# A change to a kernel

A Trainium2 kernel in raw Bass for eight cores. Each change is traced through the code before it is run; then its result is given, and at the end why.

## The inputs

From the reference program:

~~~python
kernel_name = 'mk_seq_preln_d1_jaxref_1024_b08b44'
~~~

The reference program's inputs, by name, type and shape, before any split over the cores:

~~~text
L0_attn_x: float32 [8, 2048, 1024]
L0_attn_Wq: float32 [1024, 1024]
L0_attn_Wk: float32 [1024, 1024]
L0_attn_Wv: float32 [1024, 1024]
L0_attn_Wo: float32 [1024, 1024]
L0_ffn_g1: float32 [1024]
L0_ffn_Wq: float32 [1024, 1024]
L0_ffn_Wdkv: float32 [1024, 512]
L0_ffn_Wuk: float32 [512, 1024]
L0_ffn_Wuv: float32 [512, 1024]
L0_ffn_Wo: float32 [1024, 1024]
L0_ffn_g2: float32 [1024]
L0_ffn_gate_w: float32 [1024, 8]
L0_ffn_w1: float32 [8, 1024, 2048]
L0_ffn_w2: float32 [8, 2048, 1024]
~~~

## The kernel

This version passes the check below. Parts that the changes do not touch are left out, as marked.

~~~python
import numpy as np
from contextlib import ExitStack
import concourse.bass as bass
import concourse.mybir as mybir
from concourse.bass import broadcast_tensor_aps
from concourse.bass_utils import run_bass_kernel_spmd
F32 = mybir.dt.float32
BF16 = mybir.dt.bfloat16
AF = mybir.ActivationFunctionType
ALU = mybir.AluOpType
AX = mybir.AxisListType
I32 = mybir.dt.int32
U32 = mybir.dt.uint32
Row = bass.IndirectOffsetOnAxis
S, D, H, DH, LAT, NE, ED = 2048, 1024, 16, 64, 512, 8, 2048
NT = S // 128
KD = D // 128
KL = LAT // 128
KH = ED // 128
NB, NA = 39, 20
BLOCK = [i // 2 if i % 2 == 0 else NB - 1 - i // 2 for i in range(NB)]
ORDER = [0, 7, 1, 6, 2, 5, 3, 4]
SKIP = 1 << 20
EPS_LN, EPS_PF, EPS_RMS = 1e-5, 1e-6, 1e-6
SEMS = (
    "dX0", "dX1", "dX2", "dX3", "dX4", "dX5", "dX6", "dX7", "dX8", "dX9", "dX10", "dX11", "dX12", "dX13", "dX14", "dX15",
    "dWk", "dWv", "dWq", "dG1", "dG2", "dGw", "dWdkv", "dWo", "dWq2", "dWuk", "dWuv", "dWo2", "dPad",
    "dCast0", "dCast7", "dCastA", "dCastB", "dYs", "dYr0", "dYr1", "dYr2", "dYr3", "dOut0", "dOut1", "dZ0", "dZ1", "dZg0", "dZg1", "dZg2", "dZg3",
    "dFirst0", "dFirst1", "dFirst2", "dFirst3", "dW1A0", "dW1A1", "dW1B0", "dW1B1", "dW2A0", "dW2A1", "dW2B0", "dW2B1", "dY",
    "v_cst", "v_pad", "v_bn", "v_st", "v_norm", "v_tr", "v_kf", "v_bd0", "v_kvb", "v_qb", "v_qf", "v_rc", "v_r", "v_qs", "v_res",
    "v_pj", "v_on", "v_orc", "v_or", "v_ti", "v_ln2", "v_y", "v_z", "v_logit", "v_rt", "v_oh", "v_gd", "v_pos", "v_bld", "v_sel", "v_meta", "v_tab",
    "v_ev", "v_ysc", "v_qp", "v_sg",
    "a_r", "a_kexp", "a_v", "a_qexp", "a_den", "a_norm", "a_pj", "a_exp", "a_ss", "a_row", "a_z", "a_gx", "a_silu",
    "g_idn", "g_ep", "g_rstd", "g_sel", "g_lc", "g_ln2", "g_ws", "g_vone", "g_mask", "g_sel2", "g_ini", "g_rc", "g_zc", "g_zr", "g_res", "g_nb",
    "t_tr", "t_k", "t_v", "t_kvacc", "t_qg", "t_den", "t_rb", "t_wo", "t_pj", "t_sc", "t_av", "t_wo2",
    "t_ti", "t_logit", "t_rank", "t_cnt", "t_xt", "t_hid", "t_ye",
)
def build():
    nc = bass.Bass("TRN2", target_bir_lowering=False)
    xin = nc.dram_tensor("x", [S, D], F32, kind="ExternalInput").ap()
    out = nc.dram_tensor("out", [S + 128, D], F32, kind="ExternalOutput").ap()
    yd = nc.dram_tensor("yd", [S, D], F32).ap()
    zd = nc.dram_tensor("zd", [S + 128, D], BF16).ap()
    wb1 = nc.dram_tensor("wb1", [NE * 128, KD * ED], BF16).ap()
    wb2 = nc.dram_tensor("wb2", [NE * 128, KH * D], BF16).ap()
# ... lines 46 to 52 left out
    ]:
        wd[name] = nc.dram_tensor(name, shape, F32, kind="ExternalInput").ap()
    accT = nc.alloc_sbuf_tensor("accT", [128, NT * 1024], F32).ap()
    N1 = nc.alloc_sbuf_tensor("N1", [128, 16384], BF16).ap()
    N2 = nc.alloc_sbuf_tensor("N2", [128, 16384], BF16).ap()
    N3 = nc.alloc_sbuf_tensor("N3", [128, 16384], BF16).ap()
    A4 = nc.alloc_sbuf_tensor("A4", [128, 8192], BF16).ap()
    WSb = nc.alloc_sbuf_tensor("WSb", [128, 4096], BF16).ap()
    stg = nc.alloc_sbuf_tensor("stg", [128, 4096], BF16).ap()
    PTb = nc.alloc_sbuf_tensor("PTb", [128, 2048], BF16).ap()
    scrF = nc.alloc_sbuf_tensor("scrF", [128, 1024], F32).ap()
    g2b = nc.alloc_sbuf_tensor("g2b", [128, 1024], BF16).ap()
    g1k = nc.alloc_sbuf_tensor("g1k", [128, 8], F32).ap()
    gwb = nc.alloc_sbuf_tensor("gwb", [128, 64], BF16).ap()
    idn = nc.alloc_sbuf_tensor("idn", [128, 128], BF16).ap()
    cOnes = nc.alloc_sbuf_tensor("cOnes", [128, 128], BF16).ap()
    neg = nc.alloc_sbuf_tensor("neg", [128, 128], BF16).ap()
    cIni = nc.alloc_sbuf_tensor("cIni", [128, 1], F32).ap()
    gts = nc.alloc_sbuf_tensor("gts", [128, 128], F32).ap()
    cst = nc.alloc_sbuf_tensor("cst", [128, 8], F32).ap()
    mv1 = nc.alloc_sbuf_tensor("mv1", [128, 32], F32).ap()
    mv2 = nc.alloc_sbuf_tensor("mv2", [128, 32], F32).ap()
    rs1 = nc.alloc_sbuf_tensor("rs1", [128, 16], F32).ap()
    rs2 = nc.alloc_sbuf_tensor("rs2", [128, 32], F32).ap()
    nb2 = nc.alloc_sbuf_tensor("nb2", [128, 16], F32).ap()
    nb1 = nc.alloc_sbuf_tensor("nb1", [128, 4], F32).ap()
    slotT = nc.alloc_sbuf_tensor("slotT", [128, 640], BF16).ap()
    bst = nc.alloc_sbuf_tensor("bst", [128, 24], F32).ap()
    sm1 = nc.alloc_sbuf_tensor("sm1", [128, 16], F32).ap()
    CONSTS = [EPS_LN, EPS_RMS, 0.0, 1.0, -1.0, -0.5, -0.5, EPS_PF]
# ... lines 83 to 85 left out
    PSQ = nc.alloc_psum_tensor("PSQ", [128, 2048], F32).ap()
    PO0 = nc.alloc_psum_tensor("PO0", [128, 1024], F32).ap()
    PO1 = nc.alloc_psum_tensor("PO1", [128, 1024], F32).ap()
    QB = [PSQ[:, i * 512:(i + 1) * 512] for i in range(4)]
    PO = [PO0, PO1]
    PS4, PS5, PS7 = PO0[:, 0:512], PO0[:, 512:1024], PO1[:, 512:1024]
    PST, PS7b = PO1[:, 0:512].bitcast(BF16), PO1[:, 512:1024].bitcast(BF16)
    SB = [PS4, PS5]
    XB = [PST, PS7b]
    DB = [PS4, PS5, PS7]
# ... lines 96 to 116 left out
    OT = stg.rearrange("p (j n) -> p j n", n=512)
    NP = 4
    PT = [N3[:, 8192 + i * 1024:8192 + (i + 1) * 1024] for i in range(NP)]
    QP = [PTb[:, 0:1024], PTb[:, 1024:2048]]
    OF = N3[:, 0:8192].bitcast(F32).rearrange("p (j n) -> p j n", n=512)
    zb = [WSb[:, 0:1024], WSb[:, 1024:2048]]
    ZT = WSb[:, 2048:3072]
    selA = WSb[:, 3072:4096]
    rt_used = [0]
    def rt_alloc(words, dtype):
        at = 12288 + rt_used[0]
        rt_used[0] += words if dtype is BF16 else 2 * words
        assert rt_used[0] <= 4096
        return N3[:, at:at + words] if dtype is BF16 else N3[:, at:at + 2 * words].bitcast(dtype)
# ... lines 131 to 144 left out
    sel = rt_alloc(40, BF16)
    metaI, gate = rt_alloc(40, I32), rt_alloc(40, F32)
    oD, oH, oL = rt_alloc(512, F32), rt_alloc(512, BF16), rt_alloc(512, BF16)
    SC = [scrF] + [N3[:, 8192 + i * 2048:8192 + (i + 1) * 2048].bitcast(F32) for i in range(2)] + [PTb.bitcast(F32)]
    SG = [N3[:, i * 2048:(i + 1) * 2048].bitcast(F32) for i in range(4)]
    ZB = zb + [selA, stg[:, 0:1024]]
    W1R = [accB[:, 0:16384], N1]
    W2R = [accB[:, 16384:32768], N2]
    zg = [stg[:, i * 1024:(i + 1) * 1024] for i in range(4)]
    xT = [WSb[:, 0:1024], WSb[:, 1024:2048]]
    hidT = [N3[:, 0:2048], N3[:, 2048:4096]]
    ysc = [N3[:, 4096:6144].bitcast(F32), N3[:, 6144:8192].bitcast(F32)]
    padrow = N2[:, 0:2048]
    def acc(t):
        return accT[:, t * 1024:(t + 1) * 1024]
    def acch(t, half):
        return accT[:, t * 1024 + half * 512:t * 1024 + (half + 1) * 512]
    TR_A, TR_B, TR_Z = 0, NT, 2 * NT
    QSEQ = [("q", tg, m) for tg in range(2) for m in range(8)] + [("m", j, h) for j in range(8) for h in range(2)] \
        + [("q", tg, m) for tg in range(2, 4) for m in range(8)]
    PJ = [("c", m, tg) for tg in range(4) for m in range(4)] + [("q", m, tg) for m in range(8) for tg in range(4)] \
        + [("k", m, tg) for m in range(8) for tg in range(4)] + [("v", t, h) for t in range(NT) for h in range(2)]
    def steps_before(g, p):
        return sum(8 * (4 * i + 4) for i in range(g)) + p * (4 * g + 4)
    NSTEP = steps_before(4, 0)
    STEPS = [(g, p, kc) for g in range(4) for p in range(8) for kc in range(4 * g + 4)]
    PLAN = {}
    for _g in (1, 2):
        for _p in range(8):
            _w = [(_g - 1, "fin", j) for j in ([0, 1] if _p == 0 else range(2, 8) if _p == 1 else [])]
            if 4 <= _p:
                _w += [(_g - 1, "zt", _p - 4), (_g - 1, "lg", _p - 4)]
            if 2 <= _p <= 5:
                _w += [(_g - 1, "y", 2 * _p - 4), (_g - 1, "y", 2 * _p - 3)]
            if _g == 2 and _p == 0:
                _w = [(0, "rank", 0)] + _w
            if _g == 2 and _p in (2, 3):
                _w.append((0, "tb", _p - 2))
            _each = -(-len(_w) // (4 * _g + 1))
            for _i, _it in enumerate(_w):
                PLAN.setdefault((_g, _p, 3 + _i // _each), []).append(_it)
    for (_p, _kc), _k, _x in [
        ((0, 3), "rank", 0), ((0, 4), "fin", 0), ((0, 5), "fin", 1), ((0, 6), "fin", 2), ((0, 7), "fin", 3),
        ((0, 8), "fin", 4), ((0, 9), "fin", 5), ((0, 10), "fin", 6), ((0, 11), "fin", 7),
        ((1, 4), "y", 0), ((1, 5), "y", 1), ((1, 9), "tb", 0), ((1, 10), "tb", 1),
        ((2, 4), "y", 2), ((2, 5), "y", 3), ((2, 9), "zt", 0), ((2, 10), "lg", 0), ((2, 11), "y", 4), ((2, 12), "y", 5),
        ((3, 4), "zt", 1), ((3, 5), "lg", 1), ((3, 6), "y", 6), ((3, 7), "y", 7), ((3, 13), "zt", 2), ((3, 14), "lg", 2),
        ((4, 9), "zt", 3), ((4, 10), "lg", 3), ((5, 9), "rank", 0), ((6, 9), "tb", 0), ((6, 10), "tb", 1),
    ]:
        _old = 1 if (_k in ("rank", "tb") and _p < 4) else 2
        PLAN.setdefault((3, _p, _kc), []).append((_old, _k, _x))
    SQUARES = {(1, 12): 8, (2, 8): 9, (3, 3): 10, (3, 11): 11}
    def window(g, p):
        return [it for kc in range(4 * g + 4) for it in PLAN.get((g, p, kc), [])]
    LAST = [(3, "fin", j) for j in range(8)] + [(3, "y", x) for x in range(6)] \
        + [(3, "zt", 0), (3, "lg", 0), (3, "y", 6), (3, "y", 7)] + [(3, k, x) for x in range(1, 4) for k in ("zt", "lg")] \
        + [(3, "rank", 0), (3, "tb", 0), (3, "tb", 1)]
    TI = [it for _g in range(1, 4) for _p in range(8) for it in window(_g, _p)] + LAST
    TIDX = {it: i for i, it in enumerate(TI)}
    stack = ExitStack()
    sm = {n: stack.enter_context(nc.semaphore(n)) for n in SEMS}
    def slot_rows(kq):
        at = kq // 4 * 512
        even, odd = N2q[:, kq % 4 * 2, at:at + 512], N2q[:, kq % 4 * 2 + 1, at:at + 512]
        return even, odd[:, 128:256], odd[:, 0:128]
    def tensor_program(pe):
        def transpose_tile(n, src16):
            if n > 0:
                pe.wait_ge(sm["v_tr"], n)
            for c in range(8):
                ins = pe.matmul(out=PST[:, c * 128:(c + 1) * 128], lhsT=src16[:, c * 128:(c + 1) * 128],
                                rhs=idn, is_transpose=True, start=(c == 0), stop=(c == 7))
            ins.then_inc(sm["t_tr"], 1)
        def kv_tile(t):
            pe.wait_ge(sm["v_kf"], t + 1)
            pe.wait_ge(sm["a_v"], t + 1)
            for j in range(8):
                pe.matmul(out=PO0[:, j * 128:(j + 1) * 128], lhsT=vslot[t % 2][:, j * 128:(j + 1) * 128],
                          rhs=kslot[t % 2][:, j * 128:(j + 1) * 128],
                          start=(t == 0 and j % 4 == 0), stop=(t == NT - 1 and j % 4 == 3))
            for j in range(8):
                ins = pe.matmul(out=PS7[:, j:j + 1], lhsT=kslot[t % 2][:, j * 128:(j + 1) * 128],
                                rhs=cOnes[:, 0:1], start=(t == 0 and j == 0), stop=(t == NT - 1 and j == 7))
            ins.then_inc(sm["t_kvacc"], 1)
# ... lines 229 to 258 left out
        def den_group(tg):
            if tg == 0:
                pe.wait_ge(sm["v_kvb"], 4)
            else:
                pe.wait_ge(sm["a_den"], tg)
            pe.wait_ge(sm["v_qf"], 8 * tg + 8)
            for j in range(8):
                ins = pe.matmul(out=PS7, lhsT=K1B[:, j, :], rhs=N2q[:, j, tg * 512:(tg + 1) * 512],
                                start=(j == 0), stop=(j == 7))
            ins.then_inc(sm["t_den"], 1)
        def scale_pair(tg, j):
            n = 8 * tg + j
            pe.wait_ge(sm["v_r"], tg + 1)
            pe.wait_ge(sm["g_sel"], 2)
            if n >= 2:
                pe.wait_ge(sm["v_qs"], n - 1)
            pe.matmul(out=SB[n % 2], lhsT=selQ[:, j * 128:(j + 1) * 128], rhs=dnH, start=True, stop=False)
            pe.matmul(out=SB[n % 2], lhsT=selQ[:, j * 128:(j + 1) * 128], rhs=dnL, start=False,
                      stop=True).then_inc(sm["t_rb"], 1)
# ... lines 278 to 373 left out
        def weighted(n):
# ... lines 375 to 378 left out
            if kc == 0 and pi >= 2:
                pe.wait_ge(sm["v_on"], pi - 1)
            if kc == 0 and n > 0 and window(*STEPS[n - 1][:2]):
                pe.wait_ge(sm["v_ti"], TIDX[window(*STEPS[n - 1][:2])[-1]] + 1)
            for o in range(2):
                ins = pe.matmul(out=PO[pi % 2][:, o * 512 + off:(o + 1) * 512],
# ... lines 385 to 388 left out
        def tail_item(it, bank, alone):
            tg, kind, x = it
            i = TIDX[it]
            pe.wait_ge(sm["v_ti"], i - (3 if alone else 1)) if i > (3 if alone else 1) else None
            if kind == "fin":
                pe.wait_ge(sm["v_or"], tg + 1)
                pe.matmul(out=bank, lhsT=selA[:, x * 128:(x + 1) * 128], rhs=oH, start=True, stop=False)
                ins = pe.matmul(out=bank, lhsT=selA[:, x * 128:(x + 1) * 128], rhs=oL, start=False, stop=True)
            elif kind == "y":
                pe.wait_ge(sm["v_ti"], TIDX[(tg, "fin", 7)] + 1)
                for j in range(8):
                    ins = pe.matmul(out=bank, lhsT=OT[:, j, (x // 2) * 128:(x // 2 + 1) * 128],
                                    rhs=Wo2[:, j, (x % 2) * 512:(x % 2 + 1) * 512], start=(j == 0), stop=(j == 7))
            elif kind == "zt":
                qt = 4 * tg + x
                if tg < 3:
                    pe.wait_ge(sm["v_z"], qt + 1)
                else:
                    pe.wait_ge(sm["a_z"], x + 1)
                rows = zb[qt % 2] if tg < 3 else ZB[x]
                for c in range(8):
                    ins = pe.matmul(out=bank.bitcast(BF16)[:, c * 128:(c + 1) * 128],
                                    lhsT=rows[:, c * 128:(c + 1) * 128], rhs=idn, is_transpose=True,
                                    start=(c == 0), stop=(c == 7))
            elif kind == "lg":
                pe.wait_ge(sm["v_ti"], TIDX[(tg, "zt", x)] + 1)
                for k in range(KD):
                    ins = pe.matmul(out=bank[:, 0:8], lhsT=ZT[:, k * 128:(k + 1) * 128],
                                    rhs=gwb[:, k * 8:(k + 1) * 8], start=(k == 0), stop=(k == KD - 1))
            elif kind == "rank":
                pe.wait_ge(sm["v_oh"], tg + 1)
                pe.matmul(out=bank[:, 0:32], lhsT=cU, rhs=ohs, start=True, stop=False)
                ins = pe.matmul(out=bank[:, 0:32], lhsT=cOnes, rhs=ohx, start=False, stop=True)
            else:
                pe.wait_ge(sm["v_bld"], 2 * tg + 2)
                n = 512 if x == 0 else 128
                for kq in range(8):
                    ins = pe.matmul(out=bank[:, 0:n], lhsT=slot_rows(kq)[1], rhs=slot_rows(kq)[0 if x == 0 else 2],
                                    start=(kq == 0), stop=(kq == 7))
            ins.then_inc(sm["t_ti"], 1)
        pe.wait_ge(sm["a_pj"], 56)
        pe.wait_ge(sm["v_pj"], 56)
        pe.wait_ge(sm["g_vone"], 2)
        pe.wait_ge(sm["g_mask"], 2)
# ... lines 433 to 437 left out
        for n, (g, p, kc) in enumerate(STEPS):
# ... lines 439 to 442 left out
            if kc == 3 and window(g, p):
                pe.wait_ge(sm["v_on"], 8 * g + p)
            for it in PLAN.get((g, p, kc), []):
                tail_item(it, PO[(p + 1) % 2][:, (TIDX[it] % 2) * 512:(TIDX[it] % 2) * 512 + 512], False)
        pe.wait_ge(sm["a_exp"], NSTEP)
        pe.wait_ge(sm["v_ti"], TIDX[(2, "tb", 1)] + 1)
        for it in LAST:
            tail_item(it, QB[TIDX[it] % 4], True)
            if it == (3, "rank", 0):
                pe.wait_ge(sm["v_on"], 32)
                pe.matmul(out=PS7[:, 0:8], lhsT=cOnes, rhs=cum, start=True, stop=True).then_inc(sm["t_cnt"], 1)
        pe.wait_ge(sm["v_ti"], TIDX[(3, "tb", 1)] + 1)
        pe.wait_ge(sm["v_sel"], 1)
        for j in range(5):
            ins = pe.matmul(out=PS5[:, j * NB:(j + 1) * NB], lhsT=slotT[:, j * 128:(j + 1) * 128], rhs=sel[:, 0:NB],
                            start=(j == 0), stop=(j == 4))
        ins.then_inc(sm["t_cnt"], 1)
        def tokens_transposed(i):
            pe.wait_ge(sm["dZg%d" % (i % 4)], 16 * (i // 4 + 1))
            if i >= 2:
                pe.wait_ge(sm["v_ev"], i - 1)
            for c in range(KD):
                ins = pe.matmul(out=XB[i % 2][:, c * 128:(c + 1) * 128], lhsT=zg[i % 4][:, c * 128:(c + 1) * 128],
                                rhs=idn, is_transpose=True, start=(c == 0), stop=(c == KD - 1))
            ins.then_inc(sm["t_xt"], 1)
        pe.wait_ge(sm["v_meta"], 1)
        pe.wait_ge(sm["a_ss"], NT)
        tokens_transposed(0)
# ... lines 471 to 507 left out
    def vector_program(v):
        def evacuate_transposed(n, dst):
            v.wait_ge(sm["t_tr"], n + 1)
            v.tensor_copy(out=dst, in_=PSTr).then_inc(sm["v_tr"], 1)
# ... lines 512 to 515 left out
        def row_stats(x, n, mv):
            b = bst[:, (n % 2) * 12:(n % 2) * 12 + 12]
            if n >= 2:
                v.wait_ge(sm["v_st"], n - 1)
            v.bn_stats(out=b[:, 0:6], in_=x[:, 0:512]).then_inc(sm["v_bn"], 1)
            v.bn_stats(out=b[:, 6:12], in_=x[:, 512:1024]).then_inc(sm["v_bn"], 1)
            v.wait_ge(sm["v_bn"], 2 * n + 2)
            v.bn_aggr(out=mv, in_=b.rearrange("p (a c) -> p a c", c=6)).then_inc(sm["v_st"], 1)
        def stats1(t):
            v.wait_ge(sm["dX%d" % t], 16)
            row_stats(acc(t), t, mv1[:, 2 * t:2 * t + 2])
        def norm1(t):
            v.wait_ge(sm["g_rstd"], t + 1)
            if t >= 2:
                v.wait_ge(sm["t_tr"], TR_A + t - 1)
            v.tensor_scalar(out=aslot[t % 2], in0=acc(t), scalar1=mv1[:, 2 * t:2 * t + 1], scalar2=rs1[:, t:t + 1],
                            op0=ALU.subtract, op1=ALU.mult).then_inc(sm["v_norm"], 1)
# ... lines 533 to 562 left out
        def reciprocals(tg):
            v.wait_ge(sm["a_den"], tg + 1)
            v.reciprocal(out=dnF, in_=dnF).then_inc(sm["v_rc"], 1)
            v.wait_ge(sm["v_rc"], 2 * tg + 1)
            if tg > 0:
                v.wait_ge(sm["t_rb"], 8 * tg)
            v.tensor_copy(out=dnH, in_=dnF).then_inc(sm["v_rc"], 1)
            v.wait_ge(sm["v_rc"], 2 * tg + 2)
            v.tensor_sub(out=dnL, in0=dnF, in1=dnH).then_inc(sm["v_r"], 1)
        def scaled(tg, j):
            n = 8 * tg + j
            q = N2q[:, j, tg * 512:(tg + 1) * 512]
            v.wait_ge(sm["t_rb"], n + 1)
            v.tensor_tensor(out=q, in0=SB[n % 2], in1=q, op=ALU.mult).then_inc(sm["v_qs"], 1)
# ... lines 577 to 620 left out
            v.tensor_copy(out=dst, in_=src).then_inc(sm["v_pj"], 1)
        rt = [0]
        def after():
            rt[0] += 1
            v.wait_ge(sm["v_rt"], rt[0])
# ... lines 626 to 656 left out
            v.tensor_add(out=ohs, in0=ohk[:, 0:32], in1=ohk[:, 32:64]).then_inc(sm["v_rt"], 1)
            v.tensor_copy(out=ohx[:, 0:8], in_=cum).then_inc(sm["v_rt"], 1)
# ... lines 659 to 664 left out
            v.tensor_add(out=cum, in0=ohx[:, 24:32], in1=ohs[:, 24:32]).then_inc(sm["v_oh"], 1)
        def slots_of(qg, bank):
            v.tensor_add(out=rkE, in0=bank[:, 0:32], in1=eoff).then_inc(sm["v_ti"], 1)
# ... lines 668 to 675 left out
            v.tensor_scalar_add(out=gs, in0=gx, scalar1=1.0).then_inc(sm["v_rt"], 1)
# ... lines 677 to 683 left out
            v.tensor_scalar_add(out=hi, in0=hi, scalar1=12582912.0).then_inc(sm["v_rt"], 1)
            v.tensor_copy(out=g8[:, 0:4], in_=gs).then_inc(sm["v_rt"], 1)
            v.tensor_tensor(out=g8[:, 4:8], in0=gs, in1=gx, op=ALU.mult).then_inc(sm["v_rt"], 1)
            rt[0] += 2
            after()
            v.tensor_scalar_add(out=hi, in0=hi, scalar1=-12582912.0).then_inc(sm["v_rt"], 1)
            v.tensor_copy(out=vals3[:, :, 2], in_=g8).then_inc(sm["v_rt"], 1)
            rt[0] += 1
            after()
            v.scalar_tensor_tensor(out=lo, in0=hi, scalar=-128.0, in1=pos, op0=ALU.mult, op1=ALU.add).then_inc(sm["v_rt"], 1)
            v.tensor_sub(out=gr, in0=g8, in1=vals3[:, :, 2]).then_inc(sm["v_rt"], 1)
# ... lines 695 to 698 left out
            v.tensor_copy(out=vals3[:, :, 1], in_=cTile[:, qg * 8:(qg + 1) * 8]).then_inc(sm["v_rt"], 1)
            v.tensor_copy(out=vals3[:, :, 3], in_=gr).then_inc(sm["v_rt"], 1)
            rt[0] += 2
            after()
            v.tensor_sub(out=gr, in0=gr, in1=vals3[:, :, 3]).then_inc(sm["v_rt"], 1)
            after()
            v.tensor_copy(out=vals3[:, :, 4], in_=gr).then_inc(sm["v_rt"], 1)
            after()
            v.engine_nop().then_inc(sm["v_pos"], 1)
        def slot_table(qg, half):
            at = half * 512
# ... lines 710 to 712 left out
            else:
                v.wait_ge(sm["t_ti"], TIDX[(qg - 1, "tb", 1)] + 1)
            place = N2q[:, 1:8:2, at + 256:at + 384]
            b0, b1 = broadcast_tensor_aps(cIota.rearrange("p (j n) -> p j n", j=1), lo[:, kq].rearrange("p (j n) -> p j n", n=1))
            v.tensor_tensor(out=place, in0=b0, in1=b1, op=ALU.is_equal).then_inc(sm["v_rt"], 1)
            b0, b1 = broadcast_tensor_aps(cIota.rearrange("p (j n) -> p j n", j=1), hi[:, kq].rearrange("p (j n) -> p j n", n=1))
            v.tensor_tensor(out=N2q[:, 1:8:2, at + 128:at + 256], in0=b0, in1=b1, op=ALU.is_equal).then_inc(sm["v_rt"], 1)
# ... lines 720 to 725 left out
            v.tensor_tensor(out=N2q[:, 0:8:2, at:at + 512].rearrange("p j (v n) -> p j v n", v=4), in0=b0, in1=b1,
                            op=ALU.mult).then_inc(sm["v_bld"], 1)
        def pair_out(g, p):
            pi = 8 * g + p
            o = PO[pi % 2]
            v.wait_ge(sm["t_av"], steps_before(g, p) + 4 * g + 4)
            if p == 0:
                if g == 0:
                    v.wait_ge(sm["g_ini"], 3)
                    v.wait_ge(sm["t_pj"], len(PJ))
                else:
                    v.wait_ge(sm["v_or"], g)
            if g > 0:
                v.wait_ge(sm["v_ti"], TIDX[(g - 1, "fin", p)] + 1)
            v.tensor_copy(out=OF[0:64, p, :], in_=o[0:64, 0:512])
            v.tensor_copy(out=OF[64:128, p, :], in_=o[64:128, 512:1024])
            if p == 0:
                v.tensor_scalar_add(out=oD[64:128, :], in0=o[64:128, 0:512], scalar1=cIni[64:128, :])
                v.tensor_scalar_add(out=oD[0:64, :], in0=o[0:64, 512:1024], scalar1=cIni[0:64, :]).then_inc(sm["v_on"], 1)
            else:
                v.wait_ge(sm["v_on"], pi)
                v.tensor_add(out=oD[64:128, :], in0=o[64:128, 0:512], in1=oD[64:128, :])
                v.tensor_add(out=oD[0:64, :], in0=o[0:64, 512:1024], in1=oD[0:64, :]).then_inc(sm["v_on"], 1)
        def group_reciprocals(g):
            v.wait_ge(sm["v_on"], 8 * g + 8)
            v.reciprocal(out=oD, in_=oD).then_inc(sm["v_orc"], 1)
            v.wait_ge(sm["v_orc"], 2 * g + 1)
            if g > 0:
                v.wait_ge(sm["t_ti"], TIDX[(g - 1, "fin", 7)] + 1)
            v.tensor_copy(out=oH, in_=oD).then_inc(sm["v_orc"], 1)
            v.wait_ge(sm["v_orc"], 2 * g + 2)
            v.tensor_sub(out=oL, in0=oD, in1=oH).then_inc(sm["v_or"], 1)
        def pad_queries(pi):
            qg, p = pi // 8, pi % 8
            if pi >= 2:
                q2, p2 = (pi - 2) // 8, (pi - 2) % 8
                v.wait_ge(sm["t_sc"], steps_before(q2, p2) + 4 * q2 + 4)
            v.tensor_copy(out=QP[p % 2][0:64, 0:512], in_=N2q[0:64, p, qg * 512:(qg + 1) * 512])
            v.tensor_copy(out=QP[p % 2][64:128, 512:1024], in_=N2q[64:128, p, qg * 512:(qg + 1) * 512]).then_inc(sm["v_qp"], 1)
        def rows_begin(qt):
            v.wait_ge(sm["dYr%d" % (qt % 4)], 16 * (qt // 4 + 1))
            if qt > 0:
                v.wait_ge(sm["g_res"], qt)
                v.wait_ge(sm["v_z"], qt)
            v.tensor_scalar(out=scrF, in0=A4f[:, qt % 4, :], scalar1=mv2[:, 2 * qt:2 * qt + 1],
                            scalar2=rs2[:, 2 * qt:2 * qt + 1], op0=ALU.subtract, op1=ALU.mult).then_inc(sm["v_ln2"], 1)
            v.wait_ge(sm["v_ln2"], qt + 1)
        def expert_input(qt):
            v.wait_ge(sm["g_zr"], qt + 1)
            v.wait_ge(sm["dG2"], 16)
            v.wait_ge(sm["a_ss"], qt + 1)
            v.scalar_tensor_tensor(out=zb[qt % 2], in0=scrF, scalar=sm1[:, 8 + qt % 2:9 + qt % 2], in1=g2b,
                                   op0=ALU.mult, op1=ALU.mult).then_inc(sm["v_z"], 1)
        def consume(it, bank):
            tg, kind, x = it
            i = TIDX[it]
            if tg < 3 and kind == "y" and x % 2 == 0:
                if x > 0:
                    expert_input(4 * tg + x // 2 - 1)
                rows_begin(4 * tg + x // 2)
            if tg < 3 and kind == "zt" and x == 2:
                expert_input(4 * tg + 3)
            v.wait_ge(sm["t_ti"], i + 1)
            if kind == "fin":
                v.tensor_tensor(out=OT[:, x, :], in0=bank, in1=OF[:, x, :], op=ALU.mult).then_inc(sm["v_ti"], 1)
            elif kind == "y":
                rows = SC[x // 2] if tg == 3 else scrF
                sh = rows[:, (x % 2) * 512:(x % 2 + 1) * 512]
                if tg == 3:
                    v.wait_ge(sm["a_row"], x // 2 + 1)
                v.tensor_add(out=sh, in0=bank, in1=sh).then_inc(sm["v_ti"], 1)
                if tg == 3 and x % 2 == 1:
                    v.wait_ge(sm["v_ti"], i + 1)
                    v.wait_ge(sm["dG2"], 16)
                    v.tensor_tensor(out=SG[x // 2], in0=rows, in1=g2b, op=ALU.mult).then_inc(sm["v_sg"], 1)
            elif kind == "zt":
                v.tensor_copy(out=ZT, in_=bank.bitcast(BF16)).then_inc(sm["v_ti"], 1)
            elif kind == "lg":
                v.tensor_copy(out=gts[:, (4 * tg + x) * 8:(4 * tg + x + 1) * 8], in_=bank[:, 0:8]).then_inc(sm["v_ti"], 1)
                if x == 3:
                    choose(tg)
            elif kind == "rank":
                slots_of(tg, bank)
                slot_table(tg, 0)
                slot_table(tg, 1)
            else:
                cols = slotT[:, 0:512] if x == 0 else slotT[:, 512:640]
                n = 512 if x == 0 else 128
                v.wait_ge(sm["v_ti"], TIDX[(tg, "rank", 0)] + 1)
                v.tensor_add(out=cols, in0=bank[:, 0:n], in1=cols).then_inc(sm["v_ti"], 1)
                if tg == 3 and x == 1:
                    v.wait_ge(sm["v_ti"], i + 1)
        v.wait_ge(sm["g_vone"], 3)
        v.wait_ge(sm["a_pj"], 24)
        v.wait_ge(sm["v_pj"], 24)
        pad_queries(0)
        pad_queries(1)
        for g in range(4):
            for p in range(8):
                pi = 8 * g + p
                if pi > 0:
                    pair_out((pi - 1) // 8, (pi - 1) % 8)
                    if pi + 1 < 32:
                        pad_queries(pi + 1)
                    if p == 0:
                        group_reciprocals(g - 1)
                for it in window(g, p):
                    consume(it, PO[(p + 1) % 2][:, (TIDX[it] % 2) * 512:(TIDX[it] % 2) * 512 + 512])
        pair_out(3, 7)
        group_reciprocals(3)
        for it in LAST[:-2]:
            consume(it, QB[TIDX[it] % 4])
        ge = SG[0][:, 0:312].rearrange("p (b e) -> p b e", e=8)
        gn = SG[0][:, 312:624].rearrange("p (b e) -> p b e", e=8)
        over = SG[0][:, 624:752].rearrange("p (e m) -> p e m", m=16)
        trp = SG[0][:, 752:816].rearrange("p (e m) -> p e m", m=8)
# ... lines 842 to 847 left out
        v.tensor_tensor(out=over, in0=b0, in1=b1, op=ALU.is_gt).then_inc(sm["v_rt"], 1)
# ... lines 849 to 851 left out
        v.tensor_scalar_max(out=nbk, in0=nbk, scalar1=1.0).then_inc(sm["v_rt"], 1)
# ... lines 853 to 855 left out
        v.tensor_tensor(out=trp, in0=b0, in1=b1, op=ALU.mult).then_inc(sm["v_rt"], 1)
# ... lines 857 to 861 left out
        v.tensor_tensor(out=ge, in0=b0, in1=b1, op=ALU.is_ge).then_inc(sm["v_rt"], 1)
        after()
        b0, b1 = broadcast_tensor_aps(ge, nbk.rearrange("p (b e) -> p b e", b=1))
        v.tensor_tensor(out=gn, in0=b0, in1=b1, op=ALU.mult).then_inc(sm["v_rt"], 1)
# ... lines 866 to 869 left out
        v.tensor_scalar_min(out=eW, in0=eb, scalar1=7.0).then_inc(sm["v_rt"], 1)
# ... lines 871 to 874 left out
        v.tensor_tensor(out=eq[:, 1:NA], in0=eW[:, 1:NA], in1=eW[:, 0:NA - 1], op=ALU.is_equal).then_inc(sm["v_rt"], 1)
        v.tensor_tensor(out=eq[:, NA:NB - 1], in0=eW[:, NA:NB - 1], in1=eW[:, NA + 1:NB], op=ALU.is_equal).then_inc(sm["v_rt"], 1)
        rt[0] += 2
        after()
        v.tensor_add(out=t1, in0=t1, in1=cBlk[:, 0:NB]).then_inc(sm["v_rt"], 1)
        after()
        v.tensor_scalar(out=sel[:, 0:NB], in0=t1, scalar1=cPart, scalar2=None, op0=ALU.is_equal).then_inc(sm["v_sel"], 1)
        for it in LAST[-2:]:
            consume(it, QB[TIDX[it] % 4])
        v.memset(eq[:, 0:1], 1.0).then_inc(sm["v_rt"], 1)
        v.memset(eq[:, NB - 1:NB], 1.0).then_inc(sm["v_rt"], 1)
        v.tensor_scalar(out=eW, in0=eW, scalar1=256.0, scalar2=cCol, op0=ALU.mult, op1=ALU.add).then_inc(sm["v_rt"], 1)
        rt[0] += 2
        after()
        v.tensor_scalar_add(out=eW1, in0=eW, scalar1=1.0).then_inc(sm["v_rt"], 1)
# ... lines 890 to 897 left out
        v.tensor_copy(out=mm, in_=PS5[:, 0:5 * NB]).then_inc(sm["v_rt"], 1)
# ... lines 899 to 901 left out
        v.tensor_add(out=gate[:, 0:NB], in0=mm[:, 2 * NB:3 * NB], in1=mm[:, 3 * NB:4 * NB]).then_inc(sm["v_rt"], 1)
        rt[0] += 1
        after()
        v.tensor_scalar_add(out=metaI[:, 0:NB], in0=idx, scalar1=cPad).then_inc(sm["v_meta"], 1)
        v.tensor_add(out=gate[:, 0:NB], in0=gate[:, 0:NB], in1=mm[:, 4 * NB:5 * NB]).then_inc(sm["v_meta"], 1)
        v.wait_ge(sm["v_meta"], 2)
        def tokens_out(i):
            v.wait_ge(sm["t_xt"], i + 1)
            v.tensor_copy(out=xT[i % 2], in_=XB[i % 2]).then_inc(sm["v_ev"], 1)
# ... lines 911 to 933 left out
        def denominators(tg):
            a.wait_ge(sm["t_den"], tg + 1)
            if tg > 0:
                a.wait_ge(sm["v_r"], tg)
            else:
                a.wait_ge(sm["t_kvacc"], NT)
            a.activation(out=dnF, in_=PS7, func=AF.Identity, bias=EPS_PF).then_inc(sm["a_den"], 1)
# ... lines 941 to 974 left out
        def gate_exp(g):
            a.wait_ge(sm["v_gd"], g + 1)
            if g > 0:
                a.wait_ge(sm["v_pos"], g)
            a.activation(out=gx, in_=gd, func=AF.Exp).then_inc(sm["a_gx"], 1)
        def square_sum(qt):
            a.wait_ge(sm["v_ti"], TIDX[(qt // 4, "y", 2 * (qt % 4) + 1)] + 1)
            if qt >= 2:
                a.wait_ge(sm["dZ%d" % (qt % 2)], 16 * (qt // 2))
                a.wait_ge(sm["t_ti"], TIDX[((qt - 2) // 4, "zt", (qt - 2) % 4)] + 1)
                a.wait_ge(sm["g_zr"], qt - 1)
            a.activation(out=zb[qt % 2], in_=scrF, func=AF.Square,
                         accum_out=sm1[:, qt % 2:qt % 2 + 1]).then_inc(sm["a_ss"], 1)
# ... lines 988 to 1032 left out
    def gpsimd_program(g):
# ... lines 1034 to 1039 left out
        def rstd1(t):
            g.wait_ge(sm["v_st"], t + 1)
            if t > 0:
                g.wait_ge(sm["g_rstd"], t)
            g.tensor_scalar_add(out=sm1[:, 4:5], in0=mv1[:, 2 * t + 1:2 * t + 2], scalar1=EPS_LN).then_inc(sm["g_ep"], 1)
            g.wait_ge(sm["g_ep"], t + 1)
            g.tensor_tensor(out=rs1[:, t:t + 1], in0=sm1[:, 4:5], in1=cst[:, 5:6], op=ALU.pow).then_inc(sm["g_rstd"], 1)
        def cast_weights(n):
            e = ORDER[n // 2]
            done = sm["dCast0" if e == 0 else "dCast7" if e == 7 else "dCastA" if n < 12 else "dCastB"]
            if n % 2 == 0:
                for h in range(2):
                    g.dma_start(out=wb1[e * 128:(e + 1) * 128, h * 8192:(h + 1) * 8192].rearrange("p (k n) -> p k n", n=1024),
                                in_=wd["w1"][e][:, h * 1024:(h + 1) * 1024].rearrange("(k p) n -> p k n", p=128)).then_inc(done, 16)
            else:
                g.dma_start(out=wb2[e * 128:(e + 1) * 128, :].rearrange("p (k n) -> p k n", n=D),
                            in_=wd["w2"][e].rearrange("(k p) n -> p k n", p=128)).then_inc(done, 16)
# ... lines 1057 to 1066 left out
        rstd1(3)
        g.dma_start(out=A4r, in_=wd["aWq"].rearrange("(k p) n -> p k n", p=128)).then_inc(sm["dWq"], 16)
        rstd1(4)
        g.dma_start(out=Wdkv, in_=wd["fWdkv"].rearrange("(k p) n -> p k n", p=128)).then_inc(sm["dWdkv"], 16)
        for t in range(5, NT):
            rstd1(t)
            if t in (6, 9, 12):
                cast_weights((6, 9, 12).index(t))
        g.wait_ge(sm["dG1"], 16)
        g.wait_ge(sm["dWdkv"], 16)
        for k in range(KD):
            ins = g.tensor_scalar_mul(out=Wdkv[:, k, :], in0=Wdkv[:, k, :], scalar1=g1k[:, k:k + 1])
        ins.then_inc(sm["g_ws"], 1)
        g.wait_ge(sm["t_k"], NT)
        g.dma_start(out=N3r[:, 0:8, :], in_=wd["aWo"].rearrange("(k p) n -> p k n", p=128)).then_inc(sm["dWo"], 16)
        def selector(dst, done):
            g.memset(dst, 1.0).then_inc(sm[done], 1)
            g.wait_ge(sm[done], 1)
            sel = dst.rearrange("p (j o d) -> p j o d", o=2, d=64)
            g.affine_select(out=sel, in_=sel, pattern=[[-1, 8], [64, 2], [0, 64]], compare_op=ALU.is_equal, fill=0.0,
                            base=-64, channel_multiplier=1).then_inc(sm[done], 1)
        g.wait_ge(sm["t_kvacc"], NT)
        selector(selQ, "g_sel")
        cast_weights(3)
        g.wait_ge(sm["t_qg"], 40)
        cast_weights(4)
        g.wait_ge(sm["t_qg"], 48)
        g.dma_start(out=A4r, in_=wd["fWq"].rearrange("(k p) n -> p k n", p=128)).then_inc(sm["dWq2"], 16)
        for t in range(NT):
            g.wait_ge(sm["v_st"], NT + t + 1)
# ... lines 1097 to 1164 left out
        def input_scale(qt):
            g.wait_ge(sm["a_ss"], qt + 1)
            if qt >= 2:
                if qt < 14:
                    g.wait_ge(sm["v_z"], qt - 1)
                else:
                    g.wait_ge(sm["a_z"], qt - 13)
                g.wait_ge(sm["g_zr"], qt - 1)
            else:
                g.wait_ge(sm["g_lc"], 3 * NT)
            g.tensor_scalar(out=sm1[:, 4 + qt % 2:5 + qt % 2], in0=sm1[:, qt % 2:qt % 2 + 1], scalar1=1.0 / 1024,
                            scalar2=EPS_RMS, op0=ALU.mult, op1=ALU.add).then_inc(sm["g_zc"], 1)
            g.wait_ge(sm["g_zc"], qt + 1)
            g.tensor_tensor(out=sm1[:, 8 + qt % 2:9 + qt % 2], in0=sm1[:, 4 + qt % 2:5 + qt % 2], in1=cst[:, 5:6],
                            op=ALU.pow).then_inc(sm["g_zr"], 1)
        def residual(qt):
            rows = scrF if qt < 12 else SC[qt - 12]
            g.tensor_add(out=A4f[:, qt % 4, :], in0=A4f[:, qt % 4, :], in1=rows).then_inc(sm["g_res"], 1)
        CASTS = {(0, 2): 9, (1, 0): 10, (1, 4): 11, (2, 0): 12, (2, 4): 13, (3, 0): 14, (3, 3): 15}
# ... lines 1184 to 1189 left out
                    residual(4 * (qg - 1) + p - 2)
        for qt in range(8, 12):
            input_scale(qt)
            residual(qt)
        for qt in range(12, NT):
            input_scale(qt)
        for qt in range(12, NT):
            residual(qt)
        def tokens(i):
            if i >= 4:
                g.wait_ge(sm["t_xt"], i - 3)
            g.indirect_dma_start(out=zg[i % 4], out_offset=None, in_=zd,
                                 in_offset=Row(ap=metaI[:, BLOCK[i]:BLOCK[i] + 1], axis=0)).then_inc(sm["dZg%d" % (i % 4)], 16)
        def weights1(i, h):
            b, s = BLOCK[i], i % 2
            g.wait_ge(sm["t_hid"], 4 * (i - 2) + 2 * h + 2)
            g.indirect_dma_start(out=W1R[s][:, h * 8192:(h + 1) * 8192], out_offset=None, in_=wh1,
                                 in_offset=Row(ap=wIdxI[h][:, b:b + 1], axis=0), bounds_check=last_row,
                                 oob_is_err=False).then_inc(sm["dW1%s%d" % ("AB"[s], h)], 16)
        def weights2(i, h):
            b, s = BLOCK[i], i % 2
            g.wait_ge(sm["t_ye"], 2 * (i - 2) + h + 1)
            g.indirect_dma_start(out=W2R[s][:, h * 8192:(h + 1) * 8192], out_offset=None, in_=wh2,
                                 in_offset=Row(ap=wIdxI[h][:, b:b + 1], axis=0), bounds_check=last_row,
                                 oob_is_err=False).then_inc(sm["dW2%s%d" % ("AB"[s], h)], 16)
        last_row = g.to_reg(NE * 256 - 1)
        g.wait_ge(sm["dPad"], 32)
        g.wait_ge(sm["dZ0"], 16 * 8)
        g.wait_ge(sm["dZ1"], 16 * 8)
        g.wait_ge(sm["v_meta"], 1)
        for i in range(3):
            tokens(i)
        g.wait_ge(sm["v_tab"], 2)
        for i in range(NB):
            if i + 3 < NB:
                tokens(i + 3)
            if i + 2 < NB:
                if i == 0:
                    g.wait_ge(sm["dCastA"], 16 * 12)
                elif i == 4:
                    g.wait_ge(sm["dCastB"], 16 * 6)
                weights1(i + 2, 0)
                weights1(i + 2, 1)
                weights2(i + 2, 0)
            g.wait_ge(sm["v_ysc"], 2 * (i + 1))
            if i > 0:
                g.wait_ge(sm["dY"], 16 * i)
            else:
                g.wait_ge(sm["dOut0"], 16 * 8)
                g.wait_ge(sm["dOut1"], 16 * 8)
            g.indirect_dma_start(out=out, out_offset=Row(ap=metaI[:, BLOCK[i]:BLOCK[i] + 1], axis=0), in_=ysc[i % 2],
                                 in_offset=None, compute_op=ALU.add).then_inc(sm["dY"], 16)
            if i + 2 < NB:
                weights2(i + 2, 1)
    def sync_program(y):
        for t in range(NT):
            if t == 2:
                y.wait_ge(sm["dWk"], 16)
            y.dma_start(out=acc(t), in_=xin[t * 128:(t + 1) * 128, :]).then_inc(sm["dX%d" % t], 16)
        y.wait_ge(sm["v_pad"], 1)
        y.dma_start(out=out[S:S + 128, :], in_=padrow.bitcast(F32)).then_inc(sm["dPad"], 16)
        y.dma_start(out=zd[S:S + 128, :], in_=padrow[:, 0:1024]).then_inc(sm["dPad"], 16)
        for t in range(NT):
            y.wait_ge(sm["v_res"], 2 * t + 2)
            y.dma_start(out=yd[t * 128:(t + 1) * 128, :], in_=acc(t)).then_inc(sm["dYs"], 16)
        y.wait_ge(sm["dYs"], 16 * NT)
        def rows_in(qt):
            y.dma_start(out=A4f[:, qt % 4, :], in_=yd[qt * 128:(qt + 1) * 128, :]).then_inc(sm["dYr%d" % (qt % 4)], 16)
        def first1(s):
            e = 7 * s
            y.wait_ge(sm["dCast%d" % e], 48)
            y.dma_start(out=W1R[s].rearrange("p (k n) -> p k n", n=2048),
                        in_=wb1[e * 128:(e + 1) * 128, :].rearrange("p (k n) -> p k n", n=2048)).then_inc(sm["dFirst%d" % (2 * s)], 16)
        def first2(s, h):
            e = 7 * s
            y.dma_start(out=W2R[s][:, h * 8192:(h + 1) * 8192].rearrange("p (k n) -> p k n", n=D),
                        in_=wb2[e * 128:(e + 1) * 128, h * 8192:(h + 1) * 8192].rearrange("p (k n) -> p k n", n=D)).then_inc(sm["dFirst%d" % (2 * s + 1)], 16)
        def store_inputs(qt):
            if qt < 12:
                y.wait_ge(sm["v_z"], qt + 1)
            else:
                y.wait_ge(sm["a_z"], qt - 11)
            y.dma_start(out=zd[qt * 128:(qt + 1) * 128, :], in_=zb[qt % 2] if qt < 12 else ZB[qt - 12]).then_inc(sm["dZ%d" % (qt % 2)], 16)
        def store_rows(qt):
            y.wait_ge(sm["g_res"], qt + 1)
            y.dma_start(out=out[qt * 128:(qt + 1) * 128, :], in_=A4f[:, qt % 4, :]).then_inc(sm["dOut%d" % (qt % 2)], 16)
        y.wait_ge(sm["t_pj"], 48)
        for qt in range(4):
            rows_in(qt)
        for qt in range(12):
            store_inputs(qt)
            store_rows(qt)
            for old in ([qt - 1] if qt % 4 > 0 else []) + ([qt] if qt % 4 == 3 else []):
                y.wait_ge(sm["dOut%d" % (old % 2)], 16 * (old // 2 + 1))
                rows_in(old + 4)
        y.wait_ge(sm["t_av"], steps_before(3, 6))
        first1(0)
        y.wait_ge(sm["t_sc"], NSTEP)
        first1(1)
        y.wait_ge(sm["t_av"], NSTEP)
        first2(0, 0)
        for qt in range(12, NT):
            store_inputs(qt)
        y.wait_ge(sm["t_ti"], TIDX[(3, "y", 7)] + 1)
        first2(0, 1)
        for qt in range(12, NT):
            store_rows(qt)
        y.wait_ge(sm["dZg1"], 16)
        first2(1, 0)
        first2(1, 1)
        y.wait_ge(sm["dY"], 16 * NB)
# ... lines 1301 to 1308 left out
NAMES = {
# ... lines 1310 to 1314 left out
def kernel(**inputs):
    nc = build()
    x = np.ascontiguousarray(np.asarray(inputs["L0_attn_x"], dtype=np.float32))
    wmap = {k: np.ascontiguousarray(np.asarray(inputs[v], dtype=np.float32)) for k, v in NAMES.items()}
    in_maps = [dict(wmap, x=x[i]) for i in range(8)]
    res = run_bass_kernel_spmd(nc, in_maps, core_ids=list(range(8)), trace=False)
    return np.stack([res.results[i]["out"][:S] for i in range(8)], axis=0)
~~~

## The check

Each version is built for the chip and then run in the instruction-level simulator with its race detector on. The run must end, and the outputs must be finite and agree with the reference within bounds. A version can fail by a data race, a semaphore race, a deadlock, NaN or inf, wrong values, a read of memory that it has not written, or a refusal by the build. The simulator fills memory that was never written with NaN and refuses most reads of bytes that still belong to an earlier tile.

## Change 1, to the kernel above

~~~diff
--- before.py
+++ after.py
@@ -28,7 +28,7 @@
     "dCast0", "dCast7", "dCastA", "dCastB", "dYs", "dYr0", "dYr1", "dYr2", "dYr3", "dOut0", "dOut1", "dZ0", "dZ1", "dZg0", "dZg1", "dZg2", "dZg3",
     "dFirst0", "dFirst1", "dFirst2", "dFirst3", "dW1A0", "dW1A1", "dW1B0", "dW1B1", "dW2A0", "dW2A1", "dW2B0", "dW2B1", "dY",
     "v_cst", "v_pad", "v_bn", "v_st", "v_norm", "v_tr", "v_kf", "v_bd0", "v_kvb", "v_qb", "v_qf", "v_rc", "v_r", "v_qs", "v_res",
-    "v_pj", "v_on", "v_orc", "v_or", "v_ti", "v_ln2", "v_y", "v_z", "v_logit", "v_rt", "v_oh", "v_gd", "v_pos", "v_bld", "v_sel", "v_meta", "v_tab",
+    "v_pj", "v_on", "v_od", "v_orc", "v_or", "v_ti", "v_ln2", "v_y", "v_z", "v_logit", "v_rt", "v_oh", "v_gd", "v_pos", "v_bld", "v_sel", "v_meta", "v_tab",
     "v_ev", "v_ysc", "v_qp", "v_sg",
     "a_r", "a_kexp", "a_v", "a_qexp", "a_den", "a_norm", "a_pj", "a_exp", "a_ss", "a_row", "a_z", "a_gx", "a_silu",
     "g_idn", "g_ep", "g_rstd", "g_sel", "g_lc", "g_ln2", "g_ws", "g_vone", "g_mask", "g_sel2", "g_ini", "g_rc", "g_zc", "g_zr", "g_res", "g_nb",
@@ -148,6 +148,7 @@
     SC = [scrF] + [N3[:, 8192 + i * 2048:8192 + (i + 1) * 2048].bitcast(F32) for i in range(2)] + [PTb.bitcast(F32)]
     SG = [N3[:, i * 2048:(i + 1) * 2048].bitcast(F32) for i in range(4)]
     ZB = zb + [selA, stg[:, 0:1024]]
+    ZTL = [ZT, stg[:, 1024:2048]]
     W1R = [accB[:, 0:16384], N1]
     W2R = [accB[:, 16384:32768], N2]
     zg = [stg[:, i * 1024:(i + 1) * 1024] for i in range(4)]
@@ -171,7 +172,7 @@
     PLAN = {}
     for _g in (1, 2):
         for _p in range(8):
-            _w = [(_g - 1, "fin", j) for j in ([0, 1] if _p == 0 else range(2, 8) if _p == 1 else [])]
+            _w = [(_g - 1, "fin", j) for j in range(8) if _p == 1]
             if 4 <= _p:
                 _w += [(_g - 1, "zt", _p - 4), (_g - 1, "lg", _p - 4)]
             if 2 <= _p <= 5:
@@ -184,9 +185,9 @@
             for _i, _it in enumerate(_w):
                 PLAN.setdefault((_g, _p, 3 + _i // _each), []).append(_it)
     for (_p, _kc), _k, _x in [
-        ((0, 3), "rank", 0), ((0, 4), "fin", 0), ((0, 5), "fin", 1), ((0, 6), "fin", 2), ((0, 7), "fin", 3),
-        ((0, 8), "fin", 4), ((0, 9), "fin", 5), ((0, 10), "fin", 6), ((0, 11), "fin", 7),
-        ((1, 4), "y", 0), ((1, 5), "y", 1), ((1, 9), "tb", 0), ((1, 10), "tb", 1),
+        ((0, 3), "rank", 0), ((0, 9), "fin", 0), ((0, 10), "fin", 1), ((0, 11), "fin", 2), ((0, 12), "fin", 3),
+        ((0, 13), "fin", 4), ((0, 14), "fin", 5), ((1, 3), "fin", 6), ((1, 4), "fin", 7),
+        ((1, 5), "y", 0), ((1, 6), "y", 1), ((1, 9), "tb", 0), ((1, 10), "tb", 1),
         ((2, 4), "y", 2), ((2, 5), "y", 3), ((2, 9), "zt", 0), ((2, 10), "lg", 0), ((2, 11), "y", 4), ((2, 12), "y", 5),
         ((3, 4), "zt", 1), ((3, 5), "lg", 1), ((3, 6), "y", 6), ((3, 7), "y", 7), ((3, 13), "zt", 2), ((3, 14), "lg", 2),
         ((4, 9), "zt", 3), ((4, 10), "lg", 3), ((5, 9), "rank", 0), ((6, 9), "tb", 0), ((6, 10), "tb", 1),
@@ -196,8 +197,8 @@
     SQUARES = {(1, 12): 8, (2, 8): 9, (3, 3): 10, (3, 11): 11}
     def window(g, p):
         return [it for kc in range(4 * g + 4) for it in PLAN.get((g, p, kc), [])]
-    LAST = [(3, "fin", j) for j in range(8)] + [(3, "y", x) for x in range(6)] \
-        + [(3, "zt", 0), (3, "lg", 0), (3, "y", 6), (3, "y", 7)] + [(3, k, x) for x in range(1, 4) for k in ("zt", "lg")] \
+    LAST = [(3, "fin", j) for j in range(8)] + [(3, "y", x) for x in range(8)] + [(3, "zt", 0)] \
+        + [it for x in range(1, 4) for it in ((3, "zt", x), (3, "lg", x - 1))] + [(3, "lg", 3)] \
         + [(3, "rank", 0), (3, "tb", 0), (3, "tb", 1)]
     TI = [it for _g in range(1, 4) for _p in range(8) for it in window(_g, _p)] + LAST
     TIDX = {it: i for i, it in enumerate(TI)}
@@ -412,8 +413,9 @@
                                     start=(c == 0), stop=(c == 7))
             elif kind == "lg":
                 pe.wait_ge(sm["v_ti"], TIDX[(tg, "zt", x)] + 1)
+                zt = ZT if tg < 3 else ZTL[x % 2]
                 for k in range(KD):
-                    ins = pe.matmul(out=bank[:, 0:8], lhsT=ZT[:, k * 128:(k + 1) * 128],
+                    ins = pe.matmul(out=bank[:, 0:8], lhsT=zt[:, k * 128:(k + 1) * 128],
                                     rhs=gwb[:, k * 8:(k + 1) * 8], start=(k == 0), stop=(k == KD - 1))
             elif kind == "rank":
                 pe.wait_ge(sm["v_oh"], tg + 1)
@@ -737,9 +739,16 @@
                     v.wait_ge(sm["v_or"], g)
             if g > 0:
                 v.wait_ge(sm["v_ti"], TIDX[(g - 1, "fin", p)] + 1)
+            if p == 7:
+                v.wait_ge(sm["v_on"], pi)
+                v.tensor_add(out=oD[64:128, :], in0=o[64:128, 0:512], in1=oD[64:128, :])
+                v.tensor_add(out=oD[0:64, :], in0=o[0:64, 512:1024], in1=oD[0:64, :]).then_inc(sm["v_od"], 1)
+                group_reciprocals(g)
             v.tensor_copy(out=OF[0:64, p, :], in_=o[0:64, 0:512])
-            v.tensor_copy(out=OF[64:128, p, :], in_=o[64:128, 512:1024])
-            if p == 0:
+            copied = v.tensor_copy(out=OF[64:128, p, :], in_=o[64:128, 512:1024])
+            if p == 7:
+                copied.then_inc(sm["v_on"], 1)
+            elif p == 0:
                 v.tensor_scalar_add(out=oD[64:128, :], in0=o[64:128, 0:512], scalar1=cIni[64:128, :])
                 v.tensor_scalar_add(out=oD[0:64, :], in0=o[0:64, 512:1024], scalar1=cIni[0:64, :]).then_inc(sm["v_on"], 1)
             else:
@@ -747,7 +756,7 @@
                 v.tensor_add(out=oD[64:128, :], in0=o[64:128, 0:512], in1=oD[64:128, :])
                 v.tensor_add(out=oD[0:64, :], in0=o[0:64, 512:1024], in1=oD[0:64, :]).then_inc(sm["v_on"], 1)
         def group_reciprocals(g):
-            v.wait_ge(sm["v_on"], 8 * g + 8)
+            v.wait_ge(sm["v_od"], g + 1)
             v.reciprocal(out=oD, in_=oD).then_inc(sm["v_orc"], 1)
             v.wait_ge(sm["v_orc"], 2 * g + 1)
             if g > 0:
@@ -787,6 +796,7 @@
                 expert_input(4 * tg + 3)
             v.wait_ge(sm["t_ti"], i + 1)
             if kind == "fin":
+                v.wait_ge(sm["v_on"], 8 * tg + x + 1)
                 v.tensor_tensor(out=OT[:, x, :], in0=bank, in1=OF[:, x, :], op=ALU.mult).then_inc(sm["v_ti"], 1)
             elif kind == "y":
                 rows = SC[x // 2] if tg == 3 else scrF
@@ -799,7 +809,9 @@
                     v.wait_ge(sm["dG2"], 16)
                     v.tensor_tensor(out=SG[x // 2], in0=rows, in1=g2b, op=ALU.mult).then_inc(sm["v_sg"], 1)
             elif kind == "zt":
-                v.tensor_copy(out=ZT, in_=bank.bitcast(BF16)).then_inc(sm["v_ti"], 1)
+                if tg == 3 and x >= 2:
+                    v.wait_ge(sm["t_ti"], TIDX[(3, "lg", x - 2)] + 1)
+                v.tensor_copy(out=ZT if tg < 3 else ZTL[x % 2], in_=bank.bitcast(BF16)).then_inc(sm["v_ti"], 1)
             elif kind == "lg":
                 v.tensor_copy(out=gts[:, (4 * tg + x) * 8:(4 * tg + x + 1) * 8], in_=bank[:, 0:8]).then_inc(sm["v_ti"], 1)
                 if x == 3:
@@ -827,12 +839,9 @@
                     pair_out((pi - 1) // 8, (pi - 1) % 8)
                     if pi + 1 < 32:
                         pad_queries(pi + 1)
-                    if p == 0:
-                        group_reciprocals(g - 1)
                 for it in window(g, p):
                     consume(it, PO[(p + 1) % 2][:, (TIDX[it] % 2) * 512:(TIDX[it] % 2) * 512 + 512])
         pair_out(3, 7)
-        group_reciprocals(3)
         for it in LAST[:-2]:
             consume(it, QB[TIDX[it] % 4])
         ge = SG[0][:, 0:312].rearrange("p (b e) -> p b e", e=8)
@@ -1070,8 +1079,8 @@
         g.dma_start(out=Wdkv, in_=wd["fWdkv"].rearrange("(k p) n -> p k n", p=128)).then_inc(sm["dWdkv"], 16)
         for t in range(5, NT):
             rstd1(t)
-            if t in (6, 9, 12):
-                cast_weights((6, 9, 12).index(t))
+            if t in (6, 9):
+                cast_weights((6, 9).index(t))
         g.wait_ge(sm["dG1"], 16)
         g.wait_ge(sm["dWdkv"], 16)
         for k in range(KD):
@@ -1087,6 +1096,7 @@
                             base=-64, channel_multiplier=1).then_inc(sm[done], 1)
         g.wait_ge(sm["t_kvacc"], NT)
         selector(selQ, "g_sel")
+        cast_weights(2)
         cast_weights(3)
         g.wait_ge(sm["t_qg"], 40)
         cast_weights(4)
@@ -1193,8 +1203,6 @@
             residual(qt)
         for qt in range(12, NT):
             input_scale(qt)
-        for qt in range(12, NT):
-            residual(qt)
         def tokens(i):
             if i >= 4:
                 g.wait_ge(sm["t_xt"], i - 3)
@@ -1219,6 +1227,8 @@
         g.wait_ge(sm["v_meta"], 1)
         for i in range(3):
             tokens(i)
+        for qt in range(12, NT):
+            residual(qt)
         g.wait_ge(sm["v_tab"], 2)
         for i in range(NB):
             if i + 3 < NB:
@@ -1231,6 +1241,8 @@
                 weights1(i + 2, 0)
                 weights1(i + 2, 1)
                 weights2(i + 2, 0)
+            if i + 2 < NB:
+                weights2(i + 2, 1)
             g.wait_ge(sm["v_ysc"], 2 * (i + 1))
             if i > 0:
                 g.wait_ge(sm["dY"], 16 * i)
@@ -1239,8 +1251,6 @@
                 g.wait_ge(sm["dOut1"], 16 * 8)
             g.indirect_dma_start(out=out, out_offset=Row(ap=metaI[:, BLOCK[i]:BLOCK[i] + 1], axis=0), in_=ysc[i % 2],
                                  in_offset=None, compute_op=ALU.add).then_inc(sm["dY"], 16)
-            if i + 2 < NB:
-                weights2(i + 2, 1)
     def sync_program(y):
         for t in range(NT):
             if t == 2:
~~~

### Trace

1. The diff in order.
 - SEMS: adds `v_od`.
 - ZTL: adds `ZTL = [ZT, stg[:, 1024:2048]]`, a second home for transposed rows in stg, which OT also covers.
 - PLAN for g = 1, 2: the eight "fin" items of the previous group now all sit in p = 1 (before: 0 and 1 in p = 0, the rest in p = 1).
 - PLAN for g = 3: fin 0..5 at p = 0, kc 9..14; fin 6, 7 at p = 1, kc 3, 4; y 0, 1 at kc 5, 6.
 - LAST: all eight y items first, then zt/lg interleaved.
 - tail_item lg and consume zt: use ZTL for tg = 3, with a `t_ti` wait for x >= 2.
 - pair_out, p = 7: oD add first, `v_od`, group_reciprocals inside, then the OF copies, with `v_on` on the last copy.
 - group_reciprocals waits on `v_od`; its two old call sites go.
 - consume fin: adds a wait on `v_on` for OF.
 - gpsimd: cast_weights(2) moves later; residual(12..15) moves after tokens(0..2); weights2(i+2, 1) moves ahead of the scatter.

2. `v_od`. It is named in SEMS, so `sm` holds it. It is incremented once per group, on the second oD add at p = 7: 1, 2, 3, 4 for g = 0..3. group_reciprocals(g) waits for g + 1. The values match, and the add precedes the wait on the Vector queue.

3. PLAN for g = 1. With `_g = 1, _p = 0`, `_w` is empty: the comprehension gives nothing for p = 0, the zt/lg branch needs p >= 4, the y branch needs 2 <= p <= 5, and the rank branch needs g = 2. So window(1, 0) is []. With p = 1, `_w` is the eight fins; `_each` = ceil(8/5) = 2, placing them at kc 3, 4, 5, 6, which lie inside 0..7. TI starts with group 1, so `TIDX[(0,"fin",0)]` = 0, and (0,"fin",7) has index 7.

4. Question: who consumes a fin before pair_out waits for it? pair_out still has, unchanged, `if g > 0:` `v.wait_ge(sm["v_ti"], TIDX[(g - 1, "fin", p)] + 1)`, because OF[:, p, :] is about to be overwritten while fin p of the previous group reads it. The Vector loop, by hand:
 - pi = 8 (g 1, p 0): pair_out(0, 7), with the reciprocals inside; pad_queries(9); window(1, 0) is empty, so nothing is consumed.
 - pi = 9 (g 1, p 1): pair_out(1, 0) comes first. It waits `t_av` for the pair, then `v_or` >= 1 (already given), then `v_ti` >= 0 + 1. Only afterwards would `for it in window(g, p): consume(...)` run fin 0 of group 0.
 The printed increments of `v_ti` sit in consume and in slots_of, which consume calls for "rank". For g = 0 every window is empty, so none has run: `v_ti` is 0. The instruction that would raise it, the multiply into OT for fin 0, stands behind the wait on the same Vector stream. Vector cannot pass its own wait.

5. Could another engine raise `v_ti`? Its value is compared with item indices counted by consume, and the tensor program only waits on it. scalar_program is partly unseen, but an increment of `v_ti` from there would break the count by which banks and items are matched. Before the change, fin 0 and 1 stood in window(1, 0) and were consumed at pi = 8, ahead of pair_out(1, 0). That placement kept the wait satisfiable, and it is what the new comprehension drops.

6. Tensor side at the same point. At step (1, 1, 3) it waits `v_on` >= 9 before its window items; `v_on` reaches 9 only at the end of pair_out(1, 0). Hence the fin matmuls are not issued either, and the two engines stay stopped. GpSimd and Sync pile up behind `v_z`, `g_res` and `t_av`.

7. g = 2 and g = 3. For g = 2, p = 0 there is only rank in the window, so pair_out(2, 0) would wait on (1,"fin",0), which lies in window(2, 1): the same cycle. For g = 3, fin 0..5 are in window(3, 0), consumed before pair_out(3, 0); fin 6, 7 are in window(3, 1), consumed before pair_out(3, 6). That group closes.

8. p = 7 order. The OF copies now follow `v_or`, so `v_or` no longer covers OF[7]; the new wait `v_on >= 8 * tg + x + 1` gives 8 * tg + 8 for x = 7, which the last copy raises. The bank o is released by that same last copy on the in-order Vector queue. oD of the next group is written after `v_or`. This part holds.

9. ZTL[1] against OT. OT j = 2, 3 covers stg columns 1024..2047. zt 1 is written after `t_ti` passes its own index, and all eight y items precede it in LAST, so the y reads are done. zt 2 rewrites ZT only after lg 0 by the explicit wait; zt 3 likewise after lg 1. lg waits its own zt through `v_ti`. tokens(1) overwrites that region after `v_meta`, past lg 3.

10. gpsimd moves. residual(12..15) now follows `v_meta`; Sync needs `g_res` 13..16 only in store_rows after its store_inputs, so the `dZ0`, `dZ1` waits ahead of it can be met, and `dZg1` comes from tokens(1) beforehand. weights2(i + 2, 1) waits `t_ye` >= 2i + 2, both halves of block i; the scatter of block i - 1 has already been issued by then. No cycle shows in the printed lines; the expert loops of Vector and Tensor are left out.

11. Weighing. The wait in pair_out(1, 0) for a fin that the same queue consumes later is met early, on every schedule, and needs no unseen line. Nothing else found is a fault. The forecast is a hang with Vector at `v_ti` >= 1.

Verdict before the run: it deadlocks (chance of passing: 3 in 100).

### Result

The version deadlocked.

~~~text
DeadlockException: Deadlock detected!
simulate(): machine quiescent with 5 timeline(s) still parked — deadlock:
  Core 0: DVE waits for an instruction of its own.
  Core 0: DVE is stuck at I-14388 (EventSemaphore, just before kernel.py:747): v_ti (Sem179) is 0 and must be >= 1. DVE I-14398 (TensorTensor, kernel.py:800) would add 1, but comes 10 instructions after this wait, on the same engine; 107 more instructions would add to it.
  Core 0: SP is stuck at I-18557 (EventSemaphore, just before kernel.py:1282): v_z (Sem182) is 0 and must be >= 1. DVE I-14450 (TensorScalarPtr, kernel.py:786) would add 1, but comes 62 instructions after I-14388, where DVE is stuck; 11 more instructions would add to it.
  Core 0: ACT is stuck at I-16202 (EventSemaphore, just before kernel.py:1002): t_sc (Sem234) is 46 and must be >= 47. PE I-3255 (Matmult, kernel.py:373) would add 1, but comes 12 instructions after I-3243, where PE is stuck; 273 more instructions would add to it.
  Core 0: PE is stuck at I-3243 (EventSemaphore, just before kernel.py:396): v_on (Sem175) is 8 and must be >= 9. DVE I-14392 (TensorScalarPtr, kernel.py:753) would add 1, but comes 4 instructions after I-14388, where DVE is stuck; 23 more instructions would add to it.
  Core 0: PL is stuck at I-17805 (EventSemaphore, just before kernel.py:1185): a_ss (Sem204) is 0 and must be >= 1. ACT I-16233 (Activation, kernel.py:995) would add 1, but comes 31 instructions after I-16202, where ACT is stuck; 15 more instructions would add to it.
~~~

## Trying a fix

Step 4 found it: DVE's `v_ti` at 0, needing 1, is `pair_out(1, 0)` waiting for `fin` 0, consumed in `window(1, 1)`. Group 2 repeats it (step 7). Repair: put `fin` 0 alone in p = 0; each later `fin` x in p = 1 already precedes `pair_out(g, x)`.

~~~diff
--- before.py
+++ after.py
@@ -173,5 +173,5 @@
     for _g in (1, 2):
         for _p in range(8):
-            _w = [(_g - 1, "fin", j) for j in range(8) if _p == 1]
+            _w = [(_g - 1, "fin", j) for j in (range(1) if _p == 0 else range(1, 8) if _p == 1 else [])]
             if 4 <= _p:
                 _w += [(_g - 1, "zt", _p - 4), (_g - 1, "lg", _p - 4)]
~~~

`window(1, 0)` and `window(2, 0)` now hold `fin` 0, consumed before `pair_out(g, 0)`; its matmuls need only `v_on` 8g and `v_or` g, raised in `pair_out(g - 1, 7)`. Seven items at p = 1 end by kc 6 or 9, and the order in TI stays. The remaining risk is a fault the hang hid in the reordered LAST list or the moved GpSimd work, where the scalar program is largely unseen. Chance of passing: 82 in 100.

The patched version passed the check.

The run confirms the cure in the simulator; the patched version was not run on a chip. The wait in `pair_out` stays, and only fin 0 of groups 0 and 1 returns to p = 0, so the change's single window for all eight is given up. The forecast's "need only `v_on` 8g and `v_or` g" is false for group 2: `tail_item` also waits there for `v_ti` >= i - 1. No run tested the kept hunks alone.

## Why change 1 failed

The rule is that where only the waiting engine raises a count, it must reach enough of the raising instructions before its own wait for the count. Here the wait keeps `OF[:, p, :]` from being overwritten before fin p of the previous group has read it. Before the change, `[0, 1] if _p == 0` let Vector consume fin 0 ahead of that wait, so that the wait could be met.

A chip would hang too. The code puts the wait ahead of its only early source in one instruction stream, and the Trainium skill's hang page names unsatisfiable semaphore waits as a cause of hangs.

The trace in hindsight. The forecast of a deadlock was right, and by the right cause. Step 4 decided it, and step 6's `v_on` >= 9 matches PE.

Step 6 is false in "GpSimd and Sync pile up behind `v_z`, `g_res` and `t_av`": SP stops at `v_z`, PL at `a_ss`, which is 0 and must be 1.

Step 5 rested partly on the left-out `scalar_program`; the message names a DVE instruction as the one that would add the first count. The group 2 cycle of step 7 was not reached by the failing run; the patched version lacks it, since the same line puts fin 0 at p = 0 there too. Step 10's doubt about the left-out expert loops closes in the simulator only: the patched version keeps the moves.

To carry over. When items of a schedule table move to a later window, check each wait on such an item's count; where the waiting engine is also the one that consumes the item, it must do so before that wait. Check this group by group, including windows that become empty.
